# A change to a kernel

A Trainium2 kernel in raw Bass. Each change is traced through the code before it is run; then its result is given, and at the end why.

## The inputs

From the reference program:

~~~python
kernel_name = 'mk_adj_preln_d2_adj_r2_2010b6'
_drawn_inputs = setup_inputs
def setup_inputs(seed: int=0):
    np.random.seed(seed)
    _w = jnp.asarray
    def _rec_inputs():
        import jax
        import jax.numpy as jnp
        _gk = jax.random.key(seed)
        x = -0.000929 + 1 * jax.random.normal(jax.random.fold_in(_gk, 1), (8192, 64), jnp.float32)
        _a = jax.random.bernoulli(jax.random.fold_in(_gk, 2), 0.000244141, (8192, 8192))
        _a = jnp.logical_or(_a, jnp.swapaxes(_a, -1, -2))
        _a = jnp.logical_or(_a, jnp.eye(8192, dtype=bool))
        _af = _a.astype(jnp.float32)
        _af = _af * jax.random.uniform(jax.random.fold_in(_gk, 3), (8192, 8192), jnp.float32, 0.05, 1)
        adj = _af
        return (x, adj)
    x, adj = _rec_inputs()
    def _L0_gnn_setup():
        import jax, jax.numpy as jnp
        import numpy as np
        P_DROP = 0.1
        key = jax.random.key(seed)
        k1, k2, k3 = jax.random.split(key, 3)
        N, D = (8192, 64)
        x = jax.random.normal(k1, (N, D), dtype=jnp.float32)
        adj = jax.random.uniform(k2, (N, N), dtype=jnp.float32)
        u = jax.random.uniform(k3, (N, D), dtype=jnp.float32)
        return {'x': x, 'adj': adj, 'u': u}
    _L0_gnn_all = _L0_gnn_setup()
    _L0_gnn_in = {k: v for k, v in _L0_gnn_all.items() if k in ('u',)}
    del _L0_gnn_all
    def _L1_gnn_setup():
        import jax, jax.numpy as jnp
        import numpy as np
        N = 8192
        F_IN = 64
        F_OUT = 64
        key = jax.random.key(seed)
        k1, k2, k3 = jax.random.split(key, 3)
        inp = jax.random.normal(k1, (N, F_IN), dtype=jnp.float32)
        adj = jax.random.uniform(k2, (N, N), dtype=jnp.float32)
        limit = np.sqrt(6.0 / (F_IN + F_OUT)).astype(np.float32)
        W = jax.random.uniform(k3, (F_IN, F_OUT), dtype=jnp.float32, minval=-limit, maxval=limit)
        b = jnp.zeros((F_OUT,), dtype=jnp.float32)
        return {'input': inp, 'adj': adj, 'W': W, 'b': b}
    _L1_gnn_all = _L1_gnn_setup()
    _L1_gnn_in = {k: v for k, v in _L1_gnn_all.items() if k in ('W', 'b')}
    del _L1_gnn_all
    return {'x': x, 'adj': adj, 'L0_gnn_u': _L0_gnn_in['u'], 'L1_gnn_W': _L1_gnn_in['W'], 'L1_gnn_b': _L1_gnn_in['b']}
def setup_inputs(seed=0):
    import zlib
    import numpy as np
    out = dict(_drawn_inputs(seed))
    spreads = {'L1_gnn_b': (0.0, 0.1)}
    factors = {}
    for name, (base, spread) in spreads.items():
        noise = np.random.default_rng([zlib.crc32(name.encode()), seed]).standard_normal(out[name].shape)
        drawn = base * np.exp(spread * noise) if base else spread * noise
        out[name] = jnp.asarray(drawn.astype(out[name].dtype))
    for name, factor in factors.items():
        out[name] = (out[name] * factor).astype(out[name].dtype)
    return out
~~~

## The kernel

This version passes the check below. Parts that the changes do not touch are left out, as marked.

~~~python
import concourse.bass as bass
from concourse import mybir
from contextlib import ExitStack
P = 128
N = 8192
D = 64
BLK = 512
BLOCKS = N // BLK
TILES = BLK // P
HALVES = 2
HALF_BLK = BLK // HALVES
HALF_TILES = TILES // HALVES
UNITS = BLOCKS + 1
PAIRS = BLOCKS // 2
KEPT = 2
SLOTS = 15
AHEAD_ROWS, AHEAD_TO = 2, BLOCKS
SEVEN_FROM = 4
SEVEN_LOAD, SEVEN_MADE, SEVEN_SETS = 2, 3, 2
SUM_BANKS, SEVEN_BANKS = 2, 4
STEP, BLOCK_LOAD, LANDING, MARGIN, H2_LEAD, ROW_LEAD, SEVEN_OFF = 0.858, 2.49, 1.6, 8.0, 8.0, 10.0, (3.0, 6.0)
PARTS = [(0, PAIRS // 2), (PAIRS // 2, PAIRS)]
PART_OF = [n for n, (p0, p1) in enumerate(PARTS) for _ in range(p0, p1)]
TERMS = [(1, 0, 0, 0, 1), (1, 1, 0, 0, 1), (2, 0, 0, 0, 1), (2, 1, 0, 0, 1),
         (1, 0, 1, 0, 1), (1, 1, 2, 1, 1), (2, 0, 2, 1, 1), (2, 1, 2, 1, 1),
         (1, 1, 3, 0, 1), (2, 0, 1, 1, 1), (2, 1, 3, 0, 1),
         (1, 1, 3, 1, 1), (2, 0, 2, 0, 1), (2, 1, 3, 1, 1),
         (1, 1, 0, 1, -1), (2, 1, 1, 1, 1)]
SQ = 32
DROP = 0.1
EPS = 1e-05
class Load:
    def __init__(self, kind, i, k):
        self.kind, self.i, self.k = kind, i, k
        self.size = 0.5 if kind == "top" and i == 0 else 1.0
        self.first = self.until = None
    def offset(self, i):
        return i % 2 * HALF_TILES * BLK if self.kind == "top" and self.i else 0
class Item:
    def __init__(self, kind, operands, k, row=None, unit=None, tiles=range(TILES)):
        self.kind, self.operands, self.k, self.row, self.unit, self.tiles = kind, operands, k, row, unit, tiles
        self.steps = 2 if kind == "one" else 3.5 if kind == "seven" else len(tiles)
        self.needs = k + 2 if tiles.stop == TILES or k else 1
        self.sum = None
    def loads(self):
        return [load for _, loads in self.operands for load in loads]
class Sum:
    def __init__(self, p, half, n):
        self.p, self.half, self.first, self.ahead, self.seven = p, half, n, None, None
def stays(i, k):
    return k <= i // 2 * 2 + 1 + KEPT
def merged(queues, windows):
    total = sum(t.steps * STEP for q in queues for t in q)
    done, now, out = [0] * len(queues), 0.0, []
    while any(d < len(q) for d, q in zip(done, queues)):
        best = None
        for n, q in enumerate(queues):
            if done[n] == len(q):
                continue
            begin, end = windows[n][0], max(total - windows[n][1], windows[n][0] + 1.0)
            if now < begin and any(d < len(r) and now >= w[0] for d, r, w in zip(done, queues, windows)):
                continue
            at = begin + (end - begin) * (done[n] + 0.5) / len(q)
            if best is None or at < best[0]:
                best = (at, n)
        t = queues[best[1]][done[best[1]]]
        done[best[1]] += 1
        out.append(t)
        now += t.steps * STEP
    return out
class Order:
    def __init__(self):
        self.whole = {}
        self.left = [[Load("left", half, pair) for pair in range(PAIRS)] for half in range(HALVES)]
        self.top = [[Load("top", p, half) for p in range(PAIRS)] for half in range(HALVES)]
        self.waiting = []
    def operand(self, i, k):
        if i == 0:
            return i, [self.left[half][k // 2] for half in range(HALVES)]
        return i, [self.whole.setdefault((i, k), Load("whole", i, k))]
    def one(self, s, k):
        return Item("one", [self.operand(s, k)], k, s, s + 1)
    def both(self, s, k):
        return Item("seven" if s >= SEVEN_FROM else "both", [self.operand(s, k)], k, s, s + 1)
    def layer_1_of(self, s):
        far = [j for j in range(s, BLOCKS) if not stays(s, j)]
        near = [j for j in range(s, BLOCKS) if stays(s, j)]
        return [self.one(s, j) for j in far + near[::-1]]
    def layer_1_of_half(self, half):
        near = [pair for pair in range(PAIRS) if stays(0, 2 * pair)]
        far = [pair for pair in range(PAIRS) if not stays(0, 2 * pair)]
        return [Item("one", [(0, [self.left[half][pair]])], 2 * pair, 0, half)
                for pair in (near + far if half == 0 else far + near[::-1])]
    def layer_2_of(self, k, ones):
        late = []
        if k % 2 == 0:
# ... lines 97 to 101 left out
        for p in range(PAIRS - 1, -1, -1):
            if 2 * p + 1 <= k:
                if stays(2 * p, k):
                    late.append(Item("pair", [self.operand(2 * p, k), self.operand(2 * p + 1, k)], k))
                else:
                    again = [(i, [Load("again", i, k)]) for i in (2 * p, 2 * p + 1)]
                    self.waiting.append((min(k + 2, BLOCKS), Item("pair", again, k)))
        return late
    def first_rows(self):
        items, kept, more, ready, here = [], [], [], [], set()
        array = transfer = 0.0
        self.taken = set()
        for unit in range(AHEAD_ROWS + HALVES):
# ... lines 115 to 161 left out
    def items(self):
        items, left = self.first_rows()
        for s in range(AHEAD_ROWS + 1, BLOCKS + 1):
            ones = self.layer_1_of(s)
            both = left + [self.both(s, j) for j in range(s - 1) if s < BLOCKS and (s, j) not in self.taken]
            left = []
            late = self.layer_2_of(s - 1, ones)
            again = [t for at, t in self.waiting if at <= s]
            if s == BLOCKS:
                items += [t for t in again if t.k < s - 1] + late + [t for t in again if t.k == s - 1]
            else:
                work = STEP * sum(t.steps for t in ones + both + late)
                loads = BLOCK_LOAD * (len(ones) + len(both) + 1)
                again = again[:max(0, int((0.97 * work - loads) / (2 * BLOCK_LOAD - 4 * STEP * 0.97)))]
                items += merged([both, ones, again, late], [SEVEN_OFF, (0, 0), (0, 0), (ROW_LEAD, 0)])
            self.waiting = [w for w in self.waiting if w[1] not in again]
        assert not self.waiting
        return items
def plan():
    items = Order().items()
# ... lines 182 to 196 left out
        load.before, load.arrived = holder[load.slot], 16 * count[load.slot]
# ... lines 198 to 203 left out
        t.nth, t.set = n, n % SEVEN_SETS
        t.at = max(t.n - SEVEN_MADE, t.loads()[0].released, sevens[n - SEVEN_SETS].n if n >= SEVEN_SETS else 0)
        assert t.at < t.n
    unit_items = {m: [[], []] for m in range(UNITS)}
    for n, t in enumerate(items):
        if t.unit is not None:
            for half in range(2):
                if t.kind == "one" or (t.kind == "both" and half != t.row % 2) or (t.kind == "mix" and half == 1):
                    unit_items[t.unit][half].append(n)
    unit_first = {m: {half: h[0] for half, h in enumerate(halves) if h} for m, halves in unit_items.items()}
    unit_last = {m: {half: h[-1] for half, h in enumerate(halves) if h} for m, halves in unit_items.items()}
    unit_end = {max(t.n for t in items if t.unit == m): m for m in range(UNITS)}
    sums, row_sum = [], {}
    for n, t in enumerate(items):
# ... lines 218 to 225 left out
            t.sum.ahead = t.row
            sums.append(t.sum)
        elif t.kind in ("both", "seven"):
            if t.row not in row_sum:
                row_sum[t.row] = Sum(t.row // 2, t.row % 2, n)
                row_sum[t.row].seven = t.row if t.kind == "seven" else None
                sums.append(row_sum[t.row])
            t.sum = row_sum[t.row]
        if t.sum is not None:
            t.sum.last = n
    done, ahead_done, opened, seven_done = 0, {}, set(), {}
    for q in sorted(sums, key=lambda q: q.last):
        q.earlier = done
        halves = {(q.p, half) for half in ((0, 1) if q.half is None else (q.half,))}
        assert not halves & opened or halves <= opened
        q.opens = not halves & opened
        opened |= halves
        done += len(TERMS) if q.seven is not None else 1 if q.ahead is None else 2
        q.done = done
# ... lines 245 to 256 left out
        q.bank = min(range(SUM_BANKS if q.last >= sevens[0].n else len(bank_free)), key=lambda b: bank_free[b])
        assert bank_free[q.bank] < q.first, "more open sums than banks"
        q.before = bank_of[q.bank]
# ... lines 260 to 265 left out
def bass_gnn(nc, x, adj, u, wb, out):
    f32 = mybir.dt.float32
    ALU, ACT, AX = mybir.AluOpType, mybir.ActivationFunctionType, mybir.AxisListType
# ... lines 269 to 273 left out
    END = len(items)
    assert sorted(ahead_done) == list(range(1, BLOCKS))
    last = items[-1]
    assert last.kind == "pair" and last.sum.first == last.sum.last == END - 1 and finals[-1] == last.sum.p
    def last_bank(part):
        return (last.sum.bank + part) % SUM_BANKS
    def nodes_of(part):
        return slice(part * BLK // 2, (part + 1) * BLK // 2)
    def row_of(m):
        return max(0, m - 1)
    def tile_of(k, j):
        return (k // 2 * TILES + j) * 2 + k % 2
    def unit_tiles(m):
        tiles = width(m) // P
        at = tile_of(row_of(m), m * HALF_TILES if m < HALVES else 0)
        return slice(at, at + 2 * tiles - 1, 2)
    def width(m):
        return HALF_BLK if m < HALVES else BLK
    with ExitStack() as ctx:
        def sb(name, shape, dt=f32):
            return ctx.enter_context(nc.sbuf_tensor(name, shape, dt))
        def sem(name):
            return ctx.enter_context(nc.semaphore(name))
        blocks = sb("blocks", [P, SLOTS, TILES * BLK])
        features = sb("features", [P, N // P, 2 * D])
        x1 = sb("x1", [P, PAIRS, BLK])
        acc = sb("acc", [P, PAIRS, BLK])
# ... lines 301 to 315 left out
        row_sums = ctx.enter_context(nc.psum_tensor("row_sums", [P, 2, BLK], f32))
        banks = ctx.enter_context(nc.psum_tensor("banks", [P, SUM_BANKS + SEVEN_BANKS, BLK], f32))
# ... lines 318 to 338 left out
        seven_made = sem("seven_made")
        seven_mixed = sem("seven_mixed")
# ... lines 341 to 343 left out
        sum_added = sem("sum_added")
# ... lines 345 to 349 left out
        rows_ready = sem("rows_ready")
        stored = sem("stored")
        block = ctx.enter_context(nc.Block())
        def final_banks(n):
            at = SUM_BANKS + n % 2 * 2
            return banks[:, at:at + 2, :]
        def quarter(t, nodes, tiles):
            tile_rows = blocks[:, t.loads()[0].slot, :].rearrange("p (t n) -> p t n", n=BLK)
            return tile_rows[:, tiles * 2:tiles * 2 + 2, nodes * HALF_BLK:(nodes + 1) * HALF_BLK]
        def features_of(t, tiles, layer):
            at = tile_of(t.k, 2 * tiles)
            return features[:, at:at + 3:2, (layer - 1) * D:layer * D]
        def x1_half(s):
            return slice((1 - s % 2) * D, (2 - s % 2) * D)
        def x1_of(m):
            s, half = row_of(m), m % HALVES if m < HALVES else 0
            return x1[x1_half(s), s // 2, half * HALF_BLK:half * HALF_BLK + width(m)]
        def x_centred_of(p):
            return centred[p % len(centred)]
        def pair_tiles(p):
            return slice(2 * p * TILES, (2 * p + 2) * TILES)
        @block.sync
        def _(sp):
            for n, (p0, p1) in enumerate(PARTS):
                t = slice(2 * p0 * TILES, 2 * p1 * TILES)
                sp.dma_start(x1[:, p0:p1, :], x[:, p0:p1, :]).then_inc(x_arrived[n], 16)
                sp.dma_start(u_sb[:, t, :], u[:, t, :]).then_inc(u_arrived[n], 16)
            for load in loads:
                if load.before is not None:
                    sp.wait_ge(used, load.before.until + 1)
                slot, i, k = load.slot, load.i, load.k
                if load.kind == "left":
                    to, of = blocks[:, slot, :], adj[i * PAIRS + k, :, :]
                elif load.kind == "top" and i == 0:
                    at = HALF_TILES * BLK
                    to, of = blocks[:, slot, 0:at], adj[BLOCKS, :, k * at:(k + 1) * at]
                elif load.kind == "top":
                    to, of = blocks[:, slot, :], adj[(2 * i + k) * BLOCKS, :, :]
                elif i == 0:
                    to = blocks[:, slot, :].rearrange("p (h c) -> p h c", h=HALVES)
                    of = adj[0:BLOCKS].rearrange("(h a) p (b c) -> a b p h c", h=HALVES, b=2)[k // 2, k % 2]
                else:
                    to, of = blocks[:, slot, :], adj[i * BLOCKS + k, :, :]
                sp.dma_start(to, of).then_inc(block_arrived[slot], 16)
            for n, p in enumerate(finals[:-1]):
                sp.wait_ge(rows_ready, 2 * n + 2)
                sp.wait_ge(finished_taken, n + 1)
                sp.dma_start(out[:, p, :], x1[:, p, :]).then_inc(stored, 16)
            for part in range(2):
                sp.wait_ge(finished_taken, PAIRS + part)
                sp.dma_start(out[:, last.sum.p, nodes_of(part)], x1[:, last.sum.p, nodes_of(part)])\
                    .then_inc(stored, 16)
            sp.wait_ge(stored, 16 * (PAIRS + 1))
        @block.gpsimd
        def _(pool):
            nc.gpsimd.memset(eps[:, 0:1], EPS).then_inc(cleared, 1)
            nc.gpsimd.memset(eps[:, 1:2], (1.0 - DROP) ** 2 * EPS).then_inc(cleared, 1)
            pool.dma_start(w_twice[0:D, :], wb).then_inc(weights_arrived, 16)
            pool.dma_start(w_twice[D:P, :], wb).then_inc(weights_arrived, 16)
            nc.gpsimd.memset(centring[:, :], 0.0).then_inc(centring_made, 1)
            pool.wait_ge(centring_made, 1)
            for n in range(2):
                half = centring[(1 - n) * D:(2 - n) * D, n * D:(n + 1) * D]
                nc.gpsimd.memset(half, -1.0 / D).then_inc(centring_made, 1)
            for n in range(2):
                pool.wait_ge(centring_made, 3 + n)
                nc.gpsimd.affine_select(out=centring[:, :], in_=centring[:, :], compare_op=ALU.not_equal,
                                        fill=1.0 - 1.0 / D, base=(2 * n - 1) * D, pattern=[[-1, 2 * D]],
                                        channel_multiplier=1).then_inc(centring_made, 1)
            for t in sevens:
                b11, b12, b21, b22 = (features_of(t, tiles, layer) for tiles in range(2) for layer in (1, 2))
                t1, t2, t3, t4 = (mixed[:, t.set, n, :, :] for n in range(4))
                pool.wait_ge(h2_ready, t.needs)
                if t.nth >= SEVEN_SETS:
                    pool.wait_ge(used, sevens[t.nth - SEVEN_SETS].n + 1)
                nc.gpsimd.tensor_tensor(t1, b12, b11, ALU.subtract).then_inc(seven_mixed, 1)
                nc.gpsimd.tensor_tensor(t3, b22, b12, ALU.subtract).then_inc(seven_mixed, 1)
                pool.wait_ge(seven_mixed, 4 * t.nth + 1)
                nc.gpsimd.tensor_tensor(t2, b22, t1, ALU.subtract).then_inc(seven_mixed, 1)
                pool.wait_ge(seven_mixed, 4 * t.nth + 3)
                nc.gpsimd.tensor_tensor(t4, t2, b21, ALU.subtract).then_inc(seven_mixed, 1)
        @block.scalar
        def _(act):
            def squares_x(p):
                act.wait_ge(x_centred, p + 1)
                nc.scalar.activation(features[:, pair_tiles(p), D:2 * D], x_centred_of(p), ACT.Square)\
                    .then_inc(x_squared, 1)
            def deviation_x(p):
                t = pair_tiles(p)
                act.wait_ge(x_summed, p + 1)
                nc.scalar.activation(dev[:, t], square[:, t], ACT.Sqrt, bias=eps[:, 1:2],
                                     scale=(1.0 - DROP) ** 2 / D).then_inc(x_dev, 1)
            act.wait_ge(cleared, 2)
            nc.scalar.activation(dev[:, 0:1], eps[:, 0:1], ACT.Sqrt).then_inc(warm, 1)
            act.wait_ge(warm, 1)
            for p in range(PAIRS):
                squares_x(p)
                deviation_x(p)
            for m in range(UNITS):
                s = row_of(m)
                tiles = width(m) // P
                base = x1_half(s).start + SQ
                part = row_sums[base:base + SQ, m % 2, 0:width(m)].rearrange("p (t a f) -> p t a f", t=tiles, f=SQ)
                act.wait_ge(row_turned, m + 1)
                if m:
                    act.wait_ge(h2_ready, m)
                for a in range(P // SQ):
                    nc.scalar.activation(turned[a * SQ:(a + 1) * SQ, 0:tiles, SQ:D], part[:, :, a, :], ACT.Copy)\
                        .then_inc(row_placed_act, 1)
                if m == 0:
                    act.wait_ge(weights_arrived, 32)
                nc.scalar.activation(x1_of(m), x1_of(m), ACT.Identity, bias=bias[x1_half(s), :]).then_inc(biased, 1)
                act.wait_ge(h2_summed, m + 1)
                nc.scalar.activation(dev2[:, 0:tiles], square2[:, 0:tiles], ACT.Sqrt, bias=eps[:, 0:1], scale=1.0 / D)\
                    .then_inc(h2_dev, 1)
        @block.vector
        def _(dve):
            def sum_squares_x(p):
                t = pair_tiles(p)
                dve.wait_ge(x_squared, p + 1)
                nc.vector.tensor_reduce(square[:, t], features[:, t, D:2 * D], AX.X, ALU.add).then_inc(x_summed, 1)
            def scale_x(p):
                t = pair_tiles(p)
                dve.wait_ge(x_dev, p + 1)
                nc.vector.reciprocal(square[:, t], dev[:, t]).then_inc(x_scale, 1)
                dve.wait_ge(x_scale, p + 1)
                dve.wait_ge(u_arrived[PART_OF[p]], 16)
                nc.vector.scalar_tensor_tensor(
                    out=u_sb[:, t, :], in0=u_sb[:, t, :], scalar=DROP,
                    in1=square[:, t].unsqueeze(2).to_broadcast([P, 2 * TILES, D]), op0=ALU.is_ge, op1=ALU.mult)\
                    .then_inc(keep_scaled, 1)
            def drop_x(p):
                dve.wait_ge(keep_scaled, p + 1)
                nc.vector.scalar_tensor_tensor(
                    out=features[:, pair_tiles(p), 0:D], in0=x_centred_of(p), scalar=0.0,
                    in1=u_sb[:, pair_tiles(p), :], op0=ALU.max, op1=ALU.mult).then_inc(xd_ready, 1)
            h2_steps, row_steps = [0], [0]
            def link2(instruction):
                h2_steps[0] += 1
                instruction.then_inc(h2_step, 1)
                dve.wait_ge(h2_step, h2_steps[0])
            def unit_of_layer_1(m):
# ... lines 492 to 511 left out
                for a in range(P // SQ):
                    nc.vector.tensor_copy(turned[a * SQ:(a + 1) * SQ, 0:tiles, 0:SQ], part[:, :, a, :])\
                        .then_inc(row_placed, 1)
                dve.wait_ge(row_placed, (m + 1) * (P // SQ))
                dve.wait_ge(row_placed_act, (m + 1) * (P // SQ))
                link2(nc.vector.tensor_reduce(mean, mine, AX.X, ALU.add))
                link2(nc.vector.scalar_tensor_tensor(out=centre, in0=mean.unsqueeze(2).to_broadcast(shape),
                                                     scalar=-1.0 / D, in1=mine, op0=ALU.mult, op1=ALU.add))
                link2(nc.vector.tensor_tensor(power, centre, centre, ALU.mult))
                nc.vector.tensor_reduce(var, power, AX.X, ALU.add).then_inc(h2_summed, 1)
                dve.wait_ge(h2_dev, m + 1)
                link2(nc.vector.reciprocal(var, std))
                nc.vector.scalar_tensor_tensor(
# ... lines 525 to 527 left out
            def make_quarters(t):
                a11, a12, a21, a22 = (quarter(t, nodes, tiles) for nodes in range(2) for tiles in range(2))
                s1, s2, s4 = (quarters[:, t.set, n, :, :] for n in range(3))
                dve.wait_ge(block_arrived[t.loads()[0].slot], t.loads()[0].arrived)
                if t.nth >= SEVEN_SETS:
                    dve.wait_ge(used, sevens[t.nth - SEVEN_SETS].n + 1)
                nc.vector.tensor_tensor(s1, a21, a22, ALU.add).then_inc(seven_made, 1)
                dve.wait_ge(seven_made, 4 * t.nth + 1)
                nc.vector.tensor_tensor(s2, s1, a11, ALU.subtract).then_inc(seven_made, 1)
                dve.wait_ge(seven_made, 4 * t.nth + 2)
                nc.vector.tensor_tensor(s4, a12, s2, ALU.subtract).then_inc(seven_made, 1)
                nc.vector.tensor_tensor(a21, a11, a21, ALU.subtract).then_inc(seven_made, 1)
            def add_seven(q):
                dve.wait_ge(used, q.last + 1)
                done = {}
                for n, (layer, nodes, bank, half, sign) in enumerate(TERMS):
                    dve.wait_ge(sum_added, q.earlier + done.get((layer, nodes), 0))
                    done[layer, nodes] = n + 1
                    at = q.half if layer == 2 else 1 - q.half
                    to = (acc if layer == 2 else x1)[at * D:(at + 1) * D, q.p, nodes_of(nodes)]
                    nc.vector.tensor_tensor(to, to, banks[half * D:(half + 1) * D, SUM_BANKS + bank, 0:HALF_BLK],
                                            ALU.add if sign > 0 else ALU.subtract).then_inc(sum_added, 1)
            def add_sum(q):
                at = slice(0, P) if q.half is None else slice(q.half * D, (q.half + 1) * D)
                dve.wait_ge(used, q.last + 1)
                if q.earlier:
                    dve.wait_ge(sum_added, q.earlier)
                else:
                    dve.wait_ge(xd_ready, PAIRS)
                mine = acc[at, q.p, :]
                if q.opens:
                    nc.vector.tensor_copy(mine, banks[at, q.bank, :]).then_inc(sum_added, 1)
                else:
                    nc.vector.tensor_tensor(mine, mine, banks[at, q.bank, :], ALU.add).then_inc(sum_added, 1)
                if q.ahead is not None:
                    at = slice((1 - q.half) * D, (2 - q.half) * D)
                    mine = x1[at, q.p, :]
                    nc.vector.tensor_tensor(mine, mine, banks[at, q.bank, :], ALU.add).then_inc(sum_added, 1)
            def pair_of_rows(p):
                n = final_of[p]
                bank, half = final_banks(n), BLK // 2
                dve.wait_ge(finished_ready, n + 1)
                if n == 0:
                    dve.wait_ge(biased, UNITS)
                left, right = x1[:, p, 0:half], x1[:, p, half:BLK]
                nc.vector.tensor_tensor(left, left, bank[:, 0, 0:half], ALU.add).then_inc(rows_ready, 1)
                nc.vector.tensor_tensor(right[0:D, :], right[0:D, :], bank[D:P, 1, 0:half], ALU.add)\
                    .then_inc(rows_ready, 1)
                nc.vector.tensor_tensor(right[D:P, :], right[D:P, :], bank[0:D, 1, 0:half], ALU.add)\
                    .then_inc(finished_taken, 1)
            for p in range(PAIRS + 1):
                if p < PAIRS:
# ... lines 580 to 583 left out
            def add_last(part):
                dve.wait_ge(last_summed, part + 1)
                dve.wait_ge(sum_added, last.sum.earlier + part)
                mine = acc[:, last.sum.p, nodes_of(part)]
                nc.vector.tensor_tensor(mine, mine, banks[:, last_bank(part), nodes_of(part)], ALU.add)\
                    .then_inc(sum_added, 1)
            def last_pair_of_rows(part):
                mine = x1[:, last.sum.p, nodes_of(part)]
                dve.wait_ge(finished_ready, PAIRS + part)
                nc.vector.tensor_tensor(mine, mine, final_banks(PAIRS - 1 + part)[:, 0, 0:BLK // 2], ALU.add)\
                    .then_inc(finished_taken, 1)
            for n in range(END - 1):
                if n in closing:
# ... lines 597 to 611 left out
        def _(pe):
            def arrived(t):
                for load in t.loads():
                    if load.first == t.n:
                        pe.wait_ge(block_arrived[load.slot], load.arrived)
            def pieces(operand, k, j):
                i, loads = operand
                if i:
                    at = loads[0].offset(i) + (j % HALF_TILES if loads[0].kind == "top" else j) * BLK
                    return [(slice(0, BLK), blocks[:, loads[0].slot, at:at + BLK])]
                found = []
                for half in range(HALVES):
                    at = ((half if loads[0].kind == "again" else k % 2) * TILES + j) * HALF_BLK
                    slot = loads[half if loads[0].kind == "left" else 0].slot
                    found.append((slice(half * HALF_BLK, (half + 1) * HALF_BLK), blocks[:, slot, at:at + HALF_BLK]))
                return found
            def layer_1(t, operand, k, j, half, first, last):
                at = slice(half * D, (half + 1) * D)
                (nodes, tile), = pieces(operand, k, j)
                return nc.tensor.matmul(row_sums[at, t.unit % 2, nodes], features[:, tile_of(k, j), 0:D], tile,
                                        start=first and t.n == unit_first[t.unit][half],
                                        stop=last and t.n == unit_last[t.unit][half])
            def layer_1_of_half_row(t):
                load = t.operands[0][1][0]
                for j in range(2 * TILES):
                    half, at = j % 2, j * HALF_BLK
                    done = nc.tensor.matmul(row_sums[half * D:(half + 1) * D, t.unit % 2, 0:HALF_BLK],
                                            features[:, tile_of(t.k + j // TILES, j % TILES), 0:D],
                                            blocks[:, load.slot, at:at + HALF_BLK],
                                            start=j < 2 and t.n == unit_first[t.unit][half],
                                            stop=j >= 2 * TILES - 2 and t.n == unit_last[t.unit][half])
                return done
            def layer_1_ahead(t, j, half):
                at = slice(half * D, (half + 1) * D)
                (nodes, tile), = pieces(t.operands[0], t.k, j)
                return nc.tensor.matmul(banks[at, t.sum.bank, nodes], features[:, tile_of(t.k, j), 0:D], tile,
                                        start=j == t.tiles[0], stop=j == t.tiles[-1])
            def layer_2(t, operand, j, half):
                at = slice(half * D, (half + 1) * D)
                (nodes, tile), = pieces(operand, t.k, j)
                return nc.tensor.matmul(banks[at, t.sum.bank, nodes], features[:, tile_of(t.k, j), D:2 * D], tile,
                                        start=t.n == t.sum.first and j == t.tiles[0],
                                        stop=t.n == t.sum.last and j == t.tiles[-1])
            def layer_2_of_row_0(t, n):
                for q in (2 * n, 2 * n + 1):
                    part, j = divmod(q, TILES)
                    nodes, tile = pieces(t.operands[0], t.k, j)[part]
                    nc.tensor.matmul(banks[0:D, t.sum.bank, nodes], features[:, tile_of(t.k, j), D:2 * D], tile,
                                     start=j == 0, stop=j == TILES - 1)
            def seven(t):
                a11, a12, s3, a22 = (quarter(t, nodes, tiles) for nodes in range(2) for tiles in range(2))
                s1, s2, s4 = (quarters[:, t.set, n, :, :] for n in range(3))
                b11, b12, b21, b22 = (features_of(t, tiles, layer) for tiles in range(2) for layer in (1, 2))
                t1, t2, t3, t4 = (mixed[:, t.set, n, :, :] for n in range(4))
                opens, closes = t.n == t.sum.first, t.n == t.sum.last
                def product(bank, half, of, by, j, only=False):
                    return nc.tensor.matmul(banks[half * D:(half + 1) * D, SUM_BANKS + bank, 0:HALF_BLK], by[:, j, :],
                                            of[:, j, :], start=opens and (only or j == 0),
                                            stop=closes and (only or j == 1))
                def products(bank, left, right):
                    for j in range(2):
                        product(bank, 0, *left, j)
                        product(bank, 1, *right, j)
                pe.wait_ge(seven_mixed, 4 * t.nth + 4)
                products(0, (a11, b11), (a22, t4))
                pe.wait_ge(seven_made, 4 * t.nth + 1)
                products(1, (a12, b21), (s1, t1))
                pe.wait_ge(seven_made, 4 * t.nth + 3)
                products(2, (s4, b22), (s2, t2))
                pe.wait_ge(seven_made, 4 * t.nth + 4)
                product(3, 0, s3, t3, 0, only=True)
                return product(3, 1, s3, t3, 1, only=True)
            def lower(t, j):
                if t.operands[0][0] == 0:
                    layer_2_of_row_0(t, j)
                else:
                    layer_2(t, t.operands[0], j, 0)
            def multiply(t):
                s, m = t.row, t.unit
                if m is not None and m >= 2 and t.n == min(unit_first[m].values()):
                    pe.wait_ge(row_placed, (m - 1) * (P // SQ))
                    pe.wait_ge(row_placed_act, (m - 1) * (P // SQ))
                if s == 0:
                    pe.wait_ge(xd_ready, t.k // 2 + 1)
                if t.sum is not None:
                    pe.wait_ge(h2_ready, t.needs)
                    if t.n == t.sum.first and t.sum.before is not None:
                        pe.wait_ge(sum_added, t.sum.before.done)
                arrived(t)
                if s == 0:
# ... lines 702 to 704 left out
                else:
                    for j in t.tiles:
                        if t.kind == "one":
                            done = layer_1(t, t.operands[0], t.k, j, j % 2, j < 2, j >= TILES - 2)
                        elif t.kind == "both":
                            layer_1(t, t.operands[0], t.k, j, 1 - s % 2, j == 0, j == TILES - 1)
                            done = layer_2(t, t.operands[0], j, s % 2)
                        elif t.kind == "ahead":
                            layer_1_ahead(t, j, 1 - s % 2)
# ... lines 714 to 716 left out
                            done = layer_2(t, t.operands[1], j, 1)
                        else:
                            lower(t, j)
                            done = layer_1(t, t.operands[1], t.k1, j, 1, j == 0, j == TILES - 1)
                done.then_inc(used, 1)
            def finish(n, r, c, bank, acc_of):
                return nc.tensor.matmul(final_banks(n)[c * D:(c + 1) * D, bank, 0:acc_of.shape[1]],
                                        w_twice[r * D:(r + 1) * D, 0:D], acc_of, start=True, stop=True)
            def finish_pair(p):
                n = final_of[p]
                if n == 0:
                    pe.wait_ge(weights_arrived, 32)
                    pe.wait_ge(sum_added, max(seven_done.values()))
                if n >= 2:
                    pe.wait_ge(rows_ready, 2 * (n - 1))
                    pe.wait_ge(finished_taken, n - 1)
                pe.wait_ge(sum_added, closing[pair_end[p]].done)
                for bank in range(2):
                    for r in range(2):
                        done = finish(n, r, 1 - r if bank == 0 else r, bank,
                                      acc[r * D:(r + 1) * D, p, bank * BLK // 2:(bank + 1) * BLK // 2])
                done.then_inc(finished_ready, 1)
            def multiply_last(part):
                if part == 0:
                    pe.wait_ge(h2_ready, last.needs)
                    pe.wait_ge(sum_added, last.sum.before.done)
                    arrived(last)
                else:
                    pe.wait_ge(sum_added, last.sum.earlier)
                for j in range(TILES):
                    for half in range(2):
                        for nodes, tile in pieces(last.operands[half], last.k, j):
                            if nodes.stop - nodes.start == BLK:
                                tile = tile[:, nodes_of(part)]
                            elif nodes != nodes_of(part):
                                continue
                            done = nc.tensor.matmul(banks[half * D:(half + 1) * D, last_bank(part), nodes_of(part)],
                                                    features[:, tile_of(last.k, j), D:2 * D], tile,
                                                    start=j == 0, stop=j == TILES - 1)
                done.then_inc(last_summed, 1)
            def finish_last(part):
                pe.wait_ge(rows_ready, 2 * (PAIRS - 2 + part))
                pe.wait_ge(finished_taken, PAIRS - 2 + part)
                pe.wait_ge(sum_added, last.sum.earlier + 1 + part)
                for r in range(2):
                    done = finish(PAIRS - 1 + part, r, 1 - r, 0, acc[r * D:(r + 1) * D, last.sum.p, nodes_of(part)])
                done.then_inc(finished_ready, 1)
# ... lines 764 to 782 left out
def kernel(x, adj, L0_gnn_u, L1_gnn_W, L1_gnn_b):
# ... lines 784 to 786 left out
    def by_partition(a):
        return np.ascontiguousarray(np.asarray(a).reshape(PAIRS, 2, TILES, P, D).transpose(3, 0, 2, 1, 4))
    blocks = np.asarray(adj).reshape(BLOCKS, BLK, BLOCKS, TILES, P).transpose(0, 2, 4, 3, 1)
    left = blocks[0].reshape(PAIRS, 2, P, TILES, HALVES, HALF_BLK).transpose(4, 0, 2, 1, 3, 5)
# ... lines 791 to 800 left out
    args = [nc.dram_tensor(f"in_{name}", a.shape, mybir.dt.from_np(a.dtype), kind="ExternalInput").ap()
            for name, a in arrays.items()]
    out = nc.dram_tensor("out", (P, PAIRS, BLK), mybir.dt.float32, kind="ExternalOutput").ap()
# ... lines 804 to 808 left out
~~~

## The check

Each version is built for the chip and then run in the instruction-level simulator with its race detector on. The run must end, and the outputs must be finite and agree with the reference within bounds. A version can fail by a data race, a semaphore race, a deadlock, NaN or inf, wrong values, a read of memory that it has not written, or a refusal by the build. The simulator fills memory that was never written with NaN and refuses most reads of bytes that still belong to an earlier tile.

## Change 1, to the kernel above

~~~diff
--- before.py
+++ after.py
@@ -17,15 +17,15 @@
 AHEAD_ROWS, AHEAD_TO = 2, BLOCKS
 SEVEN_FROM = 4
 SEVEN_LOAD, SEVEN_MADE, SEVEN_SETS = 2, 3, 2
-SUM_BANKS, SEVEN_BANKS = 2, 4
-STEP, BLOCK_LOAD, LANDING, MARGIN, H2_LEAD, ROW_LEAD, SEVEN_OFF = 0.858, 2.49, 1.6, 8.0, 8.0, 10.0, (3.0, 6.0)
+SUM_BANKS, SEVEN_BANKS = 4, 2
+STEP, BLOCK_LOAD, LANDING, MARGIN, H2_LEAD, SEVEN_OFF, LATE_OFF = 0.858, 2.49, 1.6, 8.0, 8.0, (12.0, 8.0), (14.0, 30.0)
 PARTS = [(0, PAIRS // 2), (PAIRS // 2, PAIRS)]
 PART_OF = [n for n, (p0, p1) in enumerate(PARTS) for _ in range(p0, p1)]
-TERMS = [(1, 0, 0, 0, 1), (1, 1, 0, 0, 1), (2, 0, 0, 0, 1), (2, 1, 0, 0, 1),
-         (1, 0, 1, 0, 1), (1, 1, 2, 1, 1), (2, 0, 2, 1, 1), (2, 1, 2, 1, 1),
-         (1, 1, 3, 0, 1), (2, 0, 1, 1, 1), (2, 1, 3, 0, 1),
-         (1, 1, 3, 1, 1), (2, 0, 2, 0, 1), (2, 1, 3, 1, 1),
-         (1, 1, 0, 1, -1), (2, 1, 1, 1, 1)]
+A11_B11, S2_T2, S1_T1, S4_B22, S3_T3 = (0, 0, 0), (0, 0, 1), (1, 0, 0), (0, 1, 0), (0, 1, 1)
+BOTH_NODES = 2
+TERMS = [(1, BOTH_NODES, A11_B11, True), (1, 1, S2_T2, True), (1, 1, S3_T3, True),
+         (2, BOTH_NODES, A11_B11, True), (2, BOTH_NODES, S1_T1, True), (2, BOTH_NODES, S2_T2, True),
+         (2, BOTH_NODES, S4_B22, False)]
 SQ = 32
 DROP = 0.1
 EPS = 1e-05
@@ -81,7 +81,8 @@
     def one(self, s, k):
         return Item("one", [self.operand(s, k)], k, s, s + 1)
     def both(self, s, k):
-        return Item("seven" if s >= SEVEN_FROM else "both", [self.operand(s, k)], k, s, s + 1)
+        whole = s < SEVEN_FROM or (s, k) == (BLOCKS - 1, BLOCKS - 2)
+        return Item("both" if whole else "seven", [self.operand(s, k)], k, s, s + 1)
     def layer_1_of(self, s):
         far = [j for j in range(s, BLOCKS) if not stays(s, j)]
         near = [j for j in range(s, BLOCKS) if stays(s, j)]
@@ -173,7 +174,7 @@
                 work = STEP * sum(t.steps for t in ones + both + late)
                 loads = BLOCK_LOAD * (len(ones) + len(both) + 1)
                 again = again[:max(0, int((0.97 * work - loads) / (2 * BLOCK_LOAD - 4 * STEP * 0.97)))]
-                items += merged([both, ones, again, late], [SEVEN_OFF, (0, 0), (0, 0), (ROW_LEAD, 0)])
+                items += merged([both, ones, again, late], [SEVEN_OFF, (0, 0), (0, 0), LATE_OFF])
             self.waiting = [w for w in self.waiting if w[1] not in again]
         assert not self.waiting
         return items
@@ -208,7 +209,8 @@
     for n, t in enumerate(items):
         if t.unit is not None:
             for half in range(2):
-                if t.kind == "one" or (t.kind == "both" and half != t.row % 2) or (t.kind == "mix" and half == 1):
+                if t.kind in ("one", "seven") or (t.kind == "both" and half != t.row % 2) \
+                        or (t.kind == "mix" and half == 1):
                     unit_items[t.unit][half].append(n)
     unit_first = {m: {half: h[0] for half, h in enumerate(halves) if h} for m, halves in unit_items.items()}
     unit_last = {m: {half: h[-1] for half, h in enumerate(halves) if h} for m, halves in unit_items.items()}
@@ -226,11 +228,11 @@
             t.sum.ahead = t.row
             sums.append(t.sum)
         elif t.kind in ("both", "seven"):
-            if t.row not in row_sum:
-                row_sum[t.row] = Sum(t.row // 2, t.row % 2, n)
-                row_sum[t.row].seven = t.row if t.kind == "seven" else None
-                sums.append(row_sum[t.row])
-            t.sum = row_sum[t.row]
+            if (t.row, t.kind) not in row_sum:
+                row_sum[t.row, t.kind] = Sum(t.row // 2, t.row % 2, n)
+                row_sum[t.row, t.kind].seven = t.row if t.kind == "seven" else None
+                sums.append(row_sum[t.row, t.kind])
+            t.sum = row_sum[t.row, t.kind]
         if t.sum is not None:
             t.sum.last = n
     done, ahead_done, opened, seven_done = 0, {}, set(), {}
@@ -350,9 +352,8 @@
         rows_ready = sem("rows_ready")
         stored = sem("stored")
         block = ctx.enter_context(nc.Block())
-        def final_banks(n):
-            at = SUM_BANKS + n % 2 * 2
-            return banks[:, at:at + 2, :]
+        def final_bank(n):
+            return banks[:, SUM_BANKS + n % 2, :]
         def quarter(t, nodes, tiles):
             tile_rows = blocks[:, t.loads()[0].slot, :].rearrange("p (t n) -> p t n", n=BLK)
             return tile_rows[:, tiles * 2:tiles * 2 + 2, nodes * HALF_BLK:(nodes + 1) * HALF_BLK]
@@ -427,7 +428,7 @@
                 pool.wait_ge(seven_mixed, 4 * t.nth + 1)
                 nc.gpsimd.tensor_tensor(t2, b22, t1, ALU.subtract).then_inc(seven_mixed, 1)
                 pool.wait_ge(seven_mixed, 4 * t.nth + 3)
-                nc.gpsimd.tensor_tensor(t4, t2, b21, ALU.subtract).then_inc(seven_mixed, 1)
+                nc.gpsimd.tensor_tensor(t4, b21, t2, ALU.subtract).then_inc(seven_mixed, 1)
         @block.scalar
         def _(act):
             def squares_x(p):
@@ -532,21 +533,27 @@
                 if t.nth >= SEVEN_SETS:
                     dve.wait_ge(used, sevens[t.nth - SEVEN_SETS].n + 1)
                 nc.vector.tensor_tensor(s1, a21, a22, ALU.add).then_inc(seven_made, 1)
+                nc.vector.tensor_tensor(a21, a11, a21, ALU.subtract).then_inc(seven_made, 1)
                 dve.wait_ge(seven_made, 4 * t.nth + 1)
                 nc.vector.tensor_tensor(s2, s1, a11, ALU.subtract).then_inc(seven_made, 1)
-                dve.wait_ge(seven_made, 4 * t.nth + 2)
+                dve.wait_ge(seven_made, 4 * t.nth + 3)
                 nc.vector.tensor_tensor(s4, a12, s2, ALU.subtract).then_inc(seven_made, 1)
-                nc.vector.tensor_tensor(a21, a11, a21, ALU.subtract).then_inc(seven_made, 1)
             def add_seven(q):
                 dve.wait_ge(used, q.last + 1)
-                done = {}
-                for n, (layer, nodes, bank, half, sign) in enumerate(TERMS):
-                    dve.wait_ge(sum_added, q.earlier + done.get((layer, nodes), 0))
-                    done[layer, nodes] = n + 1
+                for n, (layer, nodes, (bank, half, column), shared) in enumerate(TERMS):
+                    if n == 0:
+                        dve.wait_ge(sum_added, q.earlier)
+                    elif TERMS[n - 1][0] == layer:
+                        dve.wait_ge(sum_added, q.earlier + n)
                     at = q.half if layer == 2 else 1 - q.half
-                    to = (acc if layer == 2 else x1)[at * D:(at + 1) * D, q.p, nodes_of(nodes)]
-                    nc.vector.tensor_tensor(to, to, banks[half * D:(half + 1) * D, SUM_BANKS + bank, 0:HALF_BLK],
-                                            ALU.add if sign > 0 else ALU.subtract).then_inc(sum_added, 1)
+                    to = (acc if layer == 2 else x1)[at * D:(at + 1) * D, q.p, :]
+                    found = banks[half * D:(half + 1) * D, SUM_BANKS + bank, :]
+                    if nodes != BOTH_NODES:
+                        to, found = to[:, nodes_of(nodes)], found[:, nodes_of(column)]
+                    elif shared:
+                        to = to.rearrange("p (h c) -> p h c", h=2)
+                        found = found[:, nodes_of(column)].unsqueeze(1).to_broadcast([D, 2, HALF_BLK])
+                    nc.vector.tensor_tensor(to, to, found, ALU.add).then_inc(sum_added, 1)
             def add_sum(q):
                 at = slice(0, P) if q.half is None else slice(q.half * D, (q.half + 1) * D)
                 dve.wait_ge(used, q.last + 1)
@@ -565,15 +572,15 @@
                     nc.vector.tensor_tensor(mine, mine, banks[at, q.bank, :], ALU.add).then_inc(sum_added, 1)
             def pair_of_rows(p):
                 n = final_of[p]
-                bank, half = final_banks(n), BLK // 2
+                bank, half = final_bank(n), BLK // 2
                 dve.wait_ge(finished_ready, n + 1)
                 if n == 0:
                     dve.wait_ge(biased, UNITS)
                 left, right = x1[:, p, 0:half], x1[:, p, half:BLK]
-                nc.vector.tensor_tensor(left, left, bank[:, 0, 0:half], ALU.add).then_inc(rows_ready, 1)
-                nc.vector.tensor_tensor(right[0:D, :], right[0:D, :], bank[D:P, 1, 0:half], ALU.add)\
+                nc.vector.tensor_tensor(left, left, bank[:, 0:half], ALU.add).then_inc(rows_ready, 1)
+                nc.vector.tensor_tensor(right[0:D, :], right[0:D, :], bank[D:P, half:BLK], ALU.add)\
                     .then_inc(rows_ready, 1)
-                nc.vector.tensor_tensor(right[D:P, :], right[D:P, :], bank[0:D, 1, 0:half], ALU.add)\
+                nc.vector.tensor_tensor(right[D:P, :], right[D:P, :], bank[0:D, half:BLK], ALU.add)\
                     .then_inc(finished_taken, 1)
             for p in range(PAIRS + 1):
                 if p < PAIRS:
@@ -590,7 +597,7 @@
             def last_pair_of_rows(part):
                 mine = x1[:, last.sum.p, nodes_of(part)]
                 dve.wait_ge(finished_ready, PAIRS + part)
-                nc.vector.tensor_tensor(mine, mine, final_banks(PAIRS - 1 + part)[:, 0, 0:BLK // 2], ALU.add)\
+                nc.vector.tensor_tensor(mine, mine, final_bank(PAIRS - 1 + part)[:, 0:BLK // 2], ALU.add)\
                     .then_inc(finished_taken, 1)
             for n in range(END - 1):
                 if n in closing:
@@ -625,12 +632,14 @@
                     slot = loads[half if loads[0].kind == "left" else 0].slot
                     found.append((slice(half * HALF_BLK, (half + 1) * HALF_BLK), blocks[:, slot, at:at + HALF_BLK]))
                 return found
-            def layer_1(t, operand, k, j, half, first, last):
+            started = {(m, half): False for m in range(UNITS) for half in range(2)}
+            def layer_1(t, operand, k, j, half, last):
                 at = slice(half * D, (half + 1) * D)
                 (nodes, tile), = pieces(operand, k, j)
+                start, started[t.unit, half] = not started[t.unit, half], True
                 return nc.tensor.matmul(row_sums[at, t.unit % 2, nodes], features[:, tile_of(k, j), 0:D], tile,
-                                        start=first and t.n == unit_first[t.unit][half],
-                                        stop=last and t.n == unit_last[t.unit][half])
+                                        start=start, stop=last and t.n == unit_last[t.unit][half],
+                                        skip_group_check=t.row >= SEVEN_FROM)
             def layer_1_of_half_row(t):
                 load = t.operands[0][1][0]
                 for j in range(2 * TILES):
@@ -664,23 +673,31 @@
                 b11, b12, b21, b22 = (features_of(t, tiles, layer) for tiles in range(2) for layer in (1, 2))
                 t1, t2, t3, t4 = (mixed[:, t.set, n, :, :] for n in range(4))
                 opens, closes = t.n == t.sum.first, t.n == t.sum.last
-                def product(bank, half, of, by, j, only=False):
-                    return nc.tensor.matmul(banks[half * D:(half + 1) * D, SUM_BANKS + bank, 0:HALF_BLK], by[:, j, :],
-                                            of[:, j, :], start=opens and (only or j == 0),
-                                            stop=closes and (only or j == 1))
-                def products(bank, left, right):
-                    for j in range(2):
-                        product(bank, 0, *left, j)
-                        product(bank, 1, *right, j)
+                def product(to, of, by, j, first=False):
+                    bank, half, column = to
+                    return nc.tensor.matmul(banks[half * D:(half + 1) * D, SUM_BANKS + bank, nodes_of(column)],
+                                            by[:, j, :], of[:, j, :], start=opens and first and j == 0,
+                                            stop=closes and j == 1, skip_group_check=True)
+                def of_layer_1(half, nodes, of, by, j):
+                    nc.tensor.matmul(row_sums[half * D:(half + 1) * D, t.unit % 2, nodes_of(nodes)], by[:, j, :],
+                                     of[:, j, :], start=not started[t.unit, half], stop=t.n == unit_last[t.unit][half],
+                                     skip_group_check=True)
+                    started[t.unit, half] = True
                 pe.wait_ge(seven_mixed, 4 * t.nth + 4)
-                products(0, (a11, b11), (a22, t4))
-                pe.wait_ge(seven_made, 4 * t.nth + 1)
-                products(1, (a12, b21), (s1, t1))
-                pe.wait_ge(seven_made, 4 * t.nth + 3)
-                products(2, (s4, b22), (s2, t2))
+                for j in range(2):
+                    product(A11_B11, a11, b11, j, first=True)
+                    of_layer_1(1, 1, a22, t4, j)
+                for j in range(2):
+                    of_layer_1(j, 0, a12, b21, j)
+                pe.wait_ge(seven_made, 4 * t.nth + 2)
+                for j in range(2):
+                    product(S1_T1, s1, t1, j, first=True)
+                    product(S3_T3, s3, t3, j, first=True)
                 pe.wait_ge(seven_made, 4 * t.nth + 4)
-                product(3, 0, s3, t3, 0, only=True)
-                return product(3, 1, s3, t3, 1, only=True)
+                for j in range(2):
+                    product(S2_T2, s2, t2, j)
+                    done = product(S4_B22, s4, b22, j)
+                return done
             def lower(t, j):
                 if t.operands[0][0] == 0:
                     layer_2_of_row_0(t, j)
@@ -705,9 +722,9 @@
                 else:
                     for j in t.tiles:
                         if t.kind == "one":
-                            done = layer_1(t, t.operands[0], t.k, j, j % 2, j < 2, j >= TILES - 2)
+                            done = layer_1(t, t.operands[0], t.k, j, j % 2, j >= TILES - 2)
                         elif t.kind == "both":
-                            layer_1(t, t.operands[0], t.k, j, 1 - s % 2, j == 0, j == TILES - 1)
+                            layer_1(t, t.operands[0], t.k, j, 1 - s % 2, j == TILES - 1)
                             done = layer_2(t, t.operands[0], j, s % 2)
                         elif t.kind == "ahead":
                             layer_1_ahead(t, j, 1 - s % 2)
@@ -717,10 +734,10 @@
                             done = layer_2(t, t.operands[1], j, 1)
                         else:
                             lower(t, j)
-                            done = layer_1(t, t.operands[1], t.k1, j, 1, j == 0, j == TILES - 1)
+                            done = layer_1(t, t.operands[1], t.k1, j, 1, j == TILES - 1)
                 done.then_inc(used, 1)
-            def finish(n, r, c, bank, acc_of):
-                return nc.tensor.matmul(final_banks(n)[c * D:(c + 1) * D, bank, 0:acc_of.shape[1]],
+            def finish(n, r, c, column, acc_of):
+                return nc.tensor.matmul(final_bank(n)[c * D:(c + 1) * D, nodes_of(column)],
                                         w_twice[r * D:(r + 1) * D, 0:D], acc_of, start=True, stop=True)
             def finish_pair(p):
                 n = final_of[p]
@@ -731,10 +748,10 @@
                     pe.wait_ge(rows_ready, 2 * (n - 1))
                     pe.wait_ge(finished_taken, n - 1)
                 pe.wait_ge(sum_added, closing[pair_end[p]].done)
-                for bank in range(2):
+                for part in range(2):
                     for r in range(2):
-                        done = finish(n, r, 1 - r if bank == 0 else r, bank,
-                                      acc[r * D:(r + 1) * D, p, bank * BLK // 2:(bank + 1) * BLK // 2])
+                        done = finish(n, r, 1 - r if part == 0 else r, part,
+                                      acc[r * D:(r + 1) * D, p, nodes_of(part)])
                 done.then_inc(finished_ready, 1)
             def multiply_last(part):
                 if part == 0:
~~~

### Trace

1. The diff, hunk by hunk.
 - Constants: `SUM_BANKS, SEVEN_BANKS` go from 2, 4 to 4, 2; `ROW_LEAD` becomes `LATE_OFF`; `TERMS` goes from 16 to 7 entries with (bank, half, column).
 - `both`: item (15, 14) becomes "both" instead of "seven".
 - `merged`: new windows for `both` and `late`.
 - `unit_items`: sevens count in both halves of `row_sums`.
 - `row_sum`: keyed by (row, kind).
 - `final_bank`: one PSUM bank per final instead of two.
 - Pool: `t4` changes sign.
 - `make_quarters`: the in-place write of `a21` moves to second place.
 - `add_seven`: 7 adds, some broadcast over two node halves.
 - `pair_of_rows`, `last_pair_of_rows`, `finish`, `finish_pair`: column halves of one bank.
 - `layer_1`: the start flag comes from the dict `started`.
 - `seven`: two products now accumulate straight into `row_sums`, the others into two banks.

2. Algebra. With s1 = a21+a22, s2 = s1-a11, s3 = a11-a21, s4 = a12-s2 and t1 = b12-b11, t2 = b22-t1, t3 = b22-b12, t4 = b21-t2:
 - Layer 1, nodes 0 needs a11·b11 + a12·b21. The first comes from `(1, BOTH_NODES, A11_B11, True)`, the second from `of_layer_1(j, 0, a12, b21, j)`.
 - Layer 1, nodes 1 needs M1 + s2t2 + s3t3 + a22(b21-t2). The three bank terms are in `TERMS`; the fourth is `of_layer_1(1, 1, a22, t4, j)`. The sign flip on Pool matches the removed subtraction.
 - Layer 2, nodes 0 needs M1 + s2t2 + s1t1 + s4b22; nodes 1 needs M1 + s2t2 + s1t1 + s3t3. The last entry has `shared` False and reads the whole of half 1 of bank 0: column 0 holds s4b22, column 1 holds s3t3. Both node halves come out right.

3. Do the bits of the shared bank keep these sums apart? On the opening item, `product(A11_B11, a11, b11, j, first=True)` starts at j=0. The Trainium skill's PSUM page says that such a matmul clears bits over the whole 2 KiB bank on the quadrants written, here partitions 0–63. S2_T2 at columns 256–511 comes later without start, so it overwrites on its first matmul and adds on its second. In half 1, S3_T3 starts first and S4_B22 follows without start. S1_T1 alone uses half 0 of bank 1. No start follows a partial sum in the same bank and quadrant: `start=opens and first and j == 0`.

4. `row_sums` bits. `started[(m, half)]` is False until the first matmul of that unit and half. If a seven is first, `of_layer_1(1, 1, ...)` starts half 1 on columns 256–511; j=0 of a12·b21 starts half 0; j=1 goes into half 1 without start and overwrites cleared columns 0–255. A later full-width "one" adds on set columns and overwrites clear ones. Row 0 uses `layer_1_of_half_row` with its own flags and units 0 and 1, which later rows (s+1 ≥ 2) never touch.

5. Bank reuse by units. A seven may now be the first writer of bank m % 2. `t.n == min(unit_first[m].values())` includes sevens through the changed `unit_items`, so the waits `row_placed >= 4(m-1)` and `row_placed_act >= 4(m-1)` precede it; units 0..m-2 are then copied out. `unit_end` already took every item with that unit, sevens included. `unit_last[t.unit][half]` exists for both halves of a seven.

6. Space in PSUM: `row_sums` 2 banks, `banks` 4+2 = 6; 8 of 8, unchanged.

7. `make_quarters`. For nth = 0: s1 makes the count 1, s3 2, s2 3, s4 4. s2 waits 1 (s1 done), s4 waits 3 (s2 done). PE waits 2 for s1 and s3, 4 for s2 and s4. The second trip offsets by 4. All match. The wait for 1 follows two outstanding increments, but both come from one in-order queue; Pool already runs t1, t3, then waits `4 * t.nth + 1`.

8. Question: s1 reads a21, and `tensor_tensor(a21, a11, a21, SUBTRACT)` writes it next with no wait. Formerly the wait for 4n+2 lay between. This is a write after a read on one engine. The skill's PSUM page states that the queue is strict FIFO, and its VectorE page that a next op not yet released waits for the pipe to empty; the latter's stale-data warning is for a read after a write. It also says that an instruction which is not held starts earlier. Here s1's reads enter the pipe before s3's at the same offsets and rates, and s3's write trails its own read of the same element. The values are safe; a detector that demands a semaphore here would be stricter than the hazard. This remains a small risk.

9. PE against the in-place write. PE reads a11, a22 and a12 early, none of which changes; it reads s3 only after `seven_made >= 4n+2`. `arrived(t)` stays in `multiply`.

10. `add_seven` counts. `done += len(TERMS)` is now 7 and seven increments follow. Terms 1 and 2 wait earlier+1 and earlier+2 on x1; term 3 opens acc and needs only the wait for `q.earlier` from n=0; terms 4 to 6 wait earlier+4, +5 and +6. Each read-modify-write sees the previous one. Shapes: `to` is [64, 2, 256], `found` is [64, 256], unsqueezed and broadcast to [64, 2, 256]; each instruction has one PSUM input, output in fp32 SBUF. Legal.

11. Row 15. (15, 14) makes a separate ordinary sum; its layer 1 part goes to `row_sums` half 0 and `add_sum` adds its layer 2 half to acc, since `ahead` is None. The two sums have the same acc half; `q.earlier` orders them.

12. Finals. n and n+2 share a bank; `rows_ready >= 2(n-1)` and `finished_taken >= n-1` mean that n-2 has been read. For the last, n = 7 waits 12 and 6, n = 8 waits 14 and 7. n = 0 waits `max(seven_done.values())`. `last_bank(1)` is the next bank mod 4, and part 1 waits `last.sum.earlier`, so every earlier sum has been taken out of it.

13. Question: do four matmuls with start in one final bank harm each other? Issue order is (r0, c1), (r1, c0) on columns 0–255, then (r0, c0), (r1, c1) on columns 256–511. Each is a complete product; a start clears bits, not data, so columns 0–255 keep their values. However, (r1, c0) and (r0, c0) come from different row tiles and write the same bank and quadrants with no wait; formerly they had two banks. The skill's PSUM page reports a collision on the chip for this pair when they overlap. Their bytes are disjoint and one queue issues them, so finite values in a simulated run should be right; whether the detector models row tiles is not shown. This is the sharpest remaining risk.

14. Left-out lines: parts of `plan`, `first_rows`, `layer_2_of`, `multiply` and `unit_of_layer_1`. The scheduling assertions (`t.at < t.n`, "more open sums than banks") depend partly on them; four sum banks loosen the second.

15. Weighing. Algebra, flags, counts and waits agree everywhere printed. The two doubts are step 13's row tiles in one bank and step 8's unwaited overwrite; neither gives wrong data under in-order issue. The riskiest new access is the shared accumulation in `row_sums`, closed by `started` with `min(unit_first[m].values())`. The forecast is a pass, with a data race as the likeliest alternative.

Verdict before the run: it passes the check (chance of passing: 66 in 100).

### Result

The version failed with a data race.

~~~text
PsumBankConflict: PSUM bank conflict (core 0): PE WRITE(banks) and the earlier PE WRITE(banks) both use PSUM bank 6, partitions 0-31, and nothing orders them: the earlier instruction is PE instruction #2692 and engine PE is only synchronized with PE instructions through #2682. PSUM collision: two Tensor Engine matmuls from different row tiles (stationary operands at SBUF partitions 64 and 0, tiling mode 64x64) write the same PSUM bank quadrant (partitions 0-63 and 0-63) without ordering. The PE array runs different row tiles of one tiling mode concurrently; on trn2 this is NRT error 1004 (PSUM_COLLISION) at 4 or more fp32 columns per matmul and silently wrong sums at 1-2 columns.
Prior Instruction I-7174 :  PE Matmult out=[dt.float32@banks_set+2048:[[3072, 64], [1, 256]]] in=[dt.float32@acc_set+265728:[[4096, 64], [1, 256]], dt.float32@w_twice_set+4160:[[65, 64], [1, 64]]] start_tensor_calc=True stop_tensor_calc=True tile_size=(64, 64) tile_position=(64, 0) 
Current Instruction I-7175 :  PE Matmult out=[dt.float32@banks_set+2304:[[3072, 64], [1, 256]]] in=[dt.float32@acc_set+3840:[[4096, 64], [1, 256]], dt.float32@w_twice_set:[[65, 64], [1, 64]]] start_tensor_calc=True stop_tensor_calc=True tile_size=(64, 64) tile_position=(0, 0) 
~~~

## Trying a fix

Step 13 found it: #2692 is (r1, c0), row tile 64, and the current matmul (r0, c0), row tile 0, both in bank 6, partitions 0-63. The c1 pair errs alike. Each half needs one row tile: `c = 1 - r` for both parts, with straight adds in `pair_of_rows`.

~~~diff
--- before.py
+++ after.py
@@ -579,7 +579,7 @@
                 left, right = x1[:, p, 0:half], x1[:, p, half:BLK]
                 nc.vector.tensor_tensor(left, left, bank[:, 0:half], ALU.add).then_inc(rows_ready, 1)
-                nc.vector.tensor_tensor(right[0:D, :], right[0:D, :], bank[D:P, half:BLK], ALU.add)\
+                nc.vector.tensor_tensor(right[0:D, :], right[0:D, :], bank[0:D, half:BLK], ALU.add)\
                     .then_inc(rows_ready, 1)
-                nc.vector.tensor_tensor(right[D:P, :], right[D:P, :], bank[0:D, half:BLK], ALU.add)\
+                nc.vector.tensor_tensor(right[D:P, :], right[D:P, :], bank[D:P, half:BLK], ALU.add)\
                     .then_inc(finished_taken, 1)
             for p in range(PAIRS + 1):
@@ -751,5 +751,5 @@
                 for part in range(2):
                     for r in range(2):
-                        done = finish(n, r, 1 - r if part == 0 else r, part,
+                        done = finish(n, r, 1 - r, part,
                                       acc[r * D:(r + 1) * D, p, nodes_of(part)])
                 done.then_inc(finished_ready, 1)
~~~

Partitions 0-63 of a final bank are now written only from row tile 64, and partitions 64-127 only from row tile 0, so queue order suffices. `acc` half r meets `x1` half 1 - r, as part 0 and `finish_last` already have it. Semaphore counts and PSUM space stay. `finish_pair` for n = 0 waits for every seven sum, so most of the run was already clean. The remaining risk is a fault or wrong values in the closing items. Chance of passing: 90 in 100.

The patched version passed the check.

The run confirms that one row tile per half of a final bank satisfies the check; the patched version was not run on a chip. The patch cures the fault. It gives up the parts' use of different array tiles, and so a possible overlap; a bank per part would also remove this collision. The forecast's "written only from row tile 64" holds for `finish` alone: `product` writes these banks with 128-partition operands, ordered by the `seven_done` wait.

## Why change 1 failed

The deciding rule stands in the message and in the Trainium skill's PSUM page: different row tiles may not write one bank and quadrant at the same time, and software must order them. Before the change, `final_banks(n)` gave each part its own bank; within a part the two matmuls differ in row tile and in quadrants.

A chip would be harmed too: the page measured error 1004 for such writes at 4 or more fp32 columns per matmul, and these have 256.

The trace in hindsight. Step 13 found the pair, called it the sharpest remaining risk, and then discounted it: "Their bytes are disjoint and one queue issues them". The page it relied on makes the rule one of bank and quadrant, not of bytes, and leaves the ordering of row tiles to software. Issue order on the queue is therefore no protection.

The printed removal of the `bank` index from `finish`, with two `r` values per `c` across the parts, showed the fault.

Step 15 called this a doubt that gives no wrong data, and named the accumulation in `row_sums` as the riskiest new access; the runs bear out neither. Step 8's unwaited overwrite of `a21` is not what the message reports, and the patched version passes with it unchanged.

To carry over. When a change packs outputs of matmuls into fewer PSUM banks, list for each bank and quadrant the start partition of every stationary operand that writes it; two different row tiles of one tiling mode there need a real ordering, whatever columns they write.
